# A change to a kernel

A Trainium2 kernel in raw Bass. Each change is traced through the code before it is run; then its result is given, and at the end why.

## The inputs

From the reference program:

~~~python
kernel_name = 'mk_lm_tower_d1_tok_ids768_r4_8b66a6'
~~~

The reference program's inputs, by name, type and shape:

~~~text
x: int32 [4, 512]
L0_tok_emb: float32 [8000, 192]
L0_tok_norm_w: float32 [2, 192]
L0_tok_in_proj_w: float32 [2, 192, 768]
L0_tok_conv_w: float32 [2, 384, 1, 4]
L0_tok_conv_b: float32 [2, 384]
L0_tok_x_proj_w: float32 [2, 384, 44]
L0_tok_dt_proj_w: float32 [2, 12, 384]
L0_tok_dt_proj_b: float32 [2, 384]
L0_tok_A_log: float32 [2, 384, 16]
L0_tok_D: float32 [2, 384]
L0_tok_out_proj_w: float32 [2, 384, 192]
L0_attn_ln_w: float32 [192]
L0_attn_ln_b: float32 [192]
L0_attn_W_in: float32 [13104, 192]
L0_attn_W_dt: float32 [384, 48]
L0_attn_conv_w: float32 [384, 4]
L0_attn_conv_b: float32 [384]
L0_attn_A_log: float32 [384, 16]
L0_attn_Dskip: float32 [384]
L0_attn_dt_bias: float32 [384]
L0_attn_norm_w: float32 [384]
L0_attn_W_res: float32 [384, 192]
L0_attn_W_out: float32 [192, 384]
L0_ffn_w_in: float32 [1024, 192]
L0_ffn_g_in: float32 [192]
L0_ffn_w_out: float32 [192, 512]
L0_ffn_g_out: float32 [512]
~~~

## The kernel

This version passes the check below. Parts that the changes do not touch are left out, as marked.

~~~python
import numpy as np
def build_program(nc, t, out):
    from contextlib import ExitStack
    import concourse.bass as bass
    from concourse import mybir
    f32, bf16, f16 = mybir.dt.float32, mybir.dt.bfloat16, mybir.dt.float16
    i32 = mybir.dt.int32
    ALU, ACT, AX = mybir.AluOpType, mybir.ActivationFunctionType, mybir.AxisListType
    ds = bass.ds
    P = 128
    SEQS, T = t["x"].shape
    VOCAB, DM = t["L0_tok_emb"].shape
    LAYERS, DI, NS = t["L0_tok_A_log"].shape
    K = t["L0_attn_conv_w"].shape[1]
    R = t["L0_tok_dt_proj_w"].shape[1]
    RM = t["L0_attn_W_dt"].shape[1]
    HID = t["L0_ffn_w_out"].shape[1]
    NC = DI // P
    TT = T // P
    HK = DM // 2
# ... lines 21 to 23 left out
    TILES = MIX_TILES + GROUPS * NS
# ... lines 25 to 27 left out
    with ctx:
        ctx.enter_context(nc.allow_non_contiguous_dma(reason="small parameters, one element per partition"))
        used = [0]
        def sb(name, shape, dt):
            n = int(np.prod(shape[1:])) * (4 if dt in (f32, i32) else 2)
            used[0] += (n + 31) // 32 * 32
            return ctx.enter_context(nc.sbuf_tensor(name, list(shape), dt))
        def sem(name):
            return ctx.enter_context(nc.semaphore(name))
        ps = ctx.enter_context(nc.psum_tensor("ps", [P, 8, 512], f32))
        C_BANK, XR_BANK, Z_BANK, DTP_BANK = (4, 7), (5, 6, 5), (6, 6, 6), (5, 6, 5)
        def bank(i, p0=0, p1=P, n=512):
            return ps[p0:p1, i, 0:n]
        h = sb("h", [P, SEQS * TT, DM], f32)
        ident = sb("ident", [P, P], f32)
        ident_b = sb("ident_b", [P, P], bf16)
        ones = sb("ones", [P, P], f32)
# ... lines 45 to 106 left out
        delta2 = sb("delta2", [P, 2, NC, T], f32)
        xdt2 = sb("xdt2", [P, 2, NC, T], f32)
        zs2 = sb("zs2", [P, 2, NC, T], f32)
        decay = sb("decay", [P, 2, NC, T], f32)
        dbu = sb("dbu", [P, 2, NC, T], f32)
        hs = sb("hs", [P, NC, T], f32)
        b_sb = sb("b_sb", [P, 2, T], f32)
        xr_pad = sb("xr_pad", [P, NC, K - 1 + T], f32)
        xc = sb("xc", [P, NC, T], f32)
        sp_e = sb("sp_e", [P, NC, T], f32)
        tokbuf = sb("tokbuf", [P, TT, 2 * P], f32)
        stat = sb("stat", [P, 64], f32)
        A_tok = sb("A_tok", [P, LAYERS, NC, NS], f32)
        cw_tok = sb("cw_tok", [P, LAYERS, NC, K], f32)
        cb_tok = sb("cb_tok", [P, LAYERS, NC], f32)
        D_tok = sb("D_tok", [P, LAYERS, NC], f32)
        dtb_tok = sb("dtb_tok", [P, LAYERS, NC], f32)
        nw_tok = sb("nw_tok", [HK, LAYERS, 2], f32)
        A_mix = sb("A_mix", [P, NC, NS], f32)
        cw_mix = sb("cw_mix", [P, NC, K], f32)
        cb_mix = sb("cb_mix", [P, NC], f32)
        D_mix = sb("D_mix", [P, NC], f32)
        dtb_mix = sb("dtb_mix", [P, NC], f32)
        nw_mix = sb("nw_mix", [P, NC], f32)
        lnp = sb("lnp", [P, 2, 2], f32)
        lnr = sb("lnr", [P, 2, DM], f32)
        sm = sb("sm", [P, 8], f32)
        rmax = sb("rmax", [P, TILES], f32)
        rinv = sb("rinv", [P, 2, NS], f32)
        rraw = sb("rraw", [P, NS], f32)
        scratch = sb("scratch", [P, 64], f32)
# ... lines 138 to 144 stand in the diff
        stages = [buf[:, :, :, :].rearrange("p a c t -> p (a c t)")[:, 0:NS * DM].rearrange("p (n k) -> p n k", n=NS) for buf in (decay, xdt2)]
        scaled_a = dbu[:, :, :, :].rearrange("p a c t -> p (a c t)")[:, 0:NS * P].rearrange("p (n k) -> p n k", n=NS)
        scaled_b = d2.rearrange("p a x -> p (a x)")[:, 0:NS * P].rearrange("p (n k) -> p n k", n=NS)
        delta_m, xdt_m, zs_m, y_m = delta2[:, 0], xdt2[:, 0], zs2[:, 0], zs2[:, 1]
        b_m = delta2[:, 1]
        splits = xdt2[:, 1].rearrange("p c t -> p (c t)").bitcast(f16).rearrange("p (a t) -> p a t", t=T)
        xh0, xl0, xh1, xl1 = splits[:, 0, :], splits[:, 1, :], splits[:, 2, :], splits[0:DM - P, 3, :]
        hlnT = sp_e
# ... lines 153 to 159 stand in the diff
            first = 4 * (k - 2) if isinstance(q, int) and q == 0 else q * NS - (NS - 2 * 4) + 4 * k
            return slice(first, first + n) if isinstance(first, int) else ds(first, n)
        def w_before(q, k):
            return 8 * q - 4 + 2 * k
        def w_groups(eng, body):
            body(0, 0)
            body(1, 1)
            with eng.Fori(0, GROUPS // 2 - 1) as i:
# ... lines 168 to 172 left out
        def s(name):
            if name not in S:
                S[name] = sem(name)
            return S[name]
# ... lines 177 to 181 left out
        def _(sp):
            def load(dst, src, name="par_loaded"):
                if name == "par_loaded":
                    loads[0] += 1
                sp.dma_start(dst, src).then_inc(s(name), 16)
            sp.wait_ge(s("xp_cleared"), 1)
            sp.dma_start(ids[:, :], t["x"].rearrange("b (j p) -> p (b j)", p=P)).then_inc(ids_loaded, 16)
            def tower_weights(it):
                lay = it // SEQS
                if not isinstance(it, int) or it > 0:
                    sp.wait_ge(s("z_done"), NC * it)
                load(in_w[:, :, :], t["L0_tok_in_proj_w"][ds(lay, 1), :, :].rearrange("l (a p) n -> p (l a) n", p=HK), "in_w_loaded")
                if not isinstance(it, int) or it > 0:
                    sp.wait_ge(s("dtp_done"), NC * it)
# ... lines 196 to 200 left out
                if not isinstance(it, int) or it > 0:
                    sp.wait_ge(s("out_done"), it)
                load(out_w[:, :, :], t["L0_tok_out_proj_w"][ds(lay, 1), :, :].rearrange("l (c p) n -> p (l c) n", p=P), "out_w_loaded")
            for l in range(LAYERS):
# ... lines 205 to 209 left out
                load(nw_tok[:, l], t["L0_tok_norm_w"][l].rearrange("(a p) -> p a", p=HK))
            tower_weights(0)
            load(A_mix[:, :, :], t["L0_attn_A_log"].rearrange("(c p) n -> p c n", p=P))
            load(cw_mix[:, :, :], t["L0_attn_conv_w"].rearrange("(c p) k -> p c k", p=P))
            for dst, name in ((cb_mix, "conv_b"), (D_mix, "Dskip"), (dtb_mix, "dt_bias"), (nw_mix, "norm_w")):
                load(dst[:, :], t["L0_attn_" + name].rearrange("(c p) -> p c", p=P))
            for k, name in enumerate(("L0_attn_ln_w", "L0_attn_ln_b")):
                col = t[name].rearrange("(k o) -> k o", o=1)
                load(lnp[:, 0, k:k + 1], col[0:P, :])
                load(lnp[0:DM - P, 1, k:k + 1], col[P:DM, :])
                load(lnp[DM - P:P, 1, k:k + 1], col[P:DM, :])
                load(lnr[:, k, :], t[name].rearrange("(o k) -> o k", o=1).to_broadcast([P, DM]))
            assert loads[0] == N_PAR
            with sp.Fori(1, ITS) as it:
                tower_weights(it)
            sp.wait_ge(s("stage_cleared"), 1)
            load(stages[0][:, 0:2 * NC, :], t["L0_attn_W_in"][0:2 * DI, :].rearrange("(a p) k -> p a k", p=P), "w_staged_even")
            load(stages[0][0:RM, 2 * NC, :], t["L0_attn_W_in"][2 * DI:2 * DI + RM, :], "w_staged_even")
            rows_bc = t["L0_attn_W_in"][2 * DI + RM:, :].rearrange("(g p n) k -> g p n k", p=P, n=NS)
            def stage_group(q, odd):
                if not isinstance(q, int) or q > 1:
                    sp.wait_ge(s("w_scaled"), w_before(q - 1, 0))
                load(stages[odd], rows_bc[ds(q - 1, 1)].rearrange("g p n k -> p (g n) k"), ("w_staged_even", "w_staged_odd")[odd])
            stage_group(1, 1)
            with sp.Fori(0, GROUPS // 2 - 1) as i:
                stage_group(2 * i + 2, 0)
                stage_group(2 * i + 3, 1)
            stage_group(GROUPS, 0)
            sp.wait_ge(s("w_scaled"), w_before(GROUPS, 0))
            load(stages[1][:, 0:NC, :], t["L0_attn_W_res"].rearrange("(c p) k -> p c k", p=P), "small_staged")
# ... lines 240 to 246 stand in the diff
            load(f_g2[:, :], t["L0_ffn_g_out"].rearrange("(o k) -> o k", o=1).to_broadcast([P, HID]), "f_loaded")
            with sp.Fori(0, SEQS) as b:
                sp.wait_ge(s("f_h_added"), b + 1)
                sp.dma_start(out[ds(b, 1)].rearrange("b (j p) k -> p (b j) k", p=P), h[:, ds(b * TT, TT), :]).then_inc(s("stored"), 16)
            sp.wait_ge(s("stored"), 16 * SEQS)
        @block.gpsimd
        def _(pool):
            g = nc.gpsimd
            def held():
                column[0] += 1
                g.tensor_tensor(scratch[:, column[0]:column[0] + 1], consts[:, 0:1], consts[:, 0:1], ALU.mult)
            g.memset(ident[:, :], 0.0)
            g.memset(sel, 0.0)
            pool.drain()
            g.affine_select(out=ident[:, :], in_=ident[:, :], compare_op=ALU.not_equal, fill=1.0,
# ... lines 262 to 266 left out
            g.memset(ones[:, :], 1.0).then_inc(s("consts_made"), 1)
            pool.wait_ge(s("ids_clamped"), 1)
            for j in range(SEQS * TT):
                g.indirect_dma_start(out=h[:, j, :], out_offset=None, in_=t["L0_tok_emb"][:, :],
                                     in_offset=bass.IndirectOffsetOnAxis(ap=ids[:, j:j + 1], axis=0)).then_inc(gathered, 16)
            def softplus_sum(nx):
                pool.wait_ge(s("sp_logs"), nx + 1)
                g.tensor_tensor(sp_r, sp_l, sp_r, ALU.add).then_inc(s("sp_summed"), 1)
            def xdt_product(nx, par):
                pool.drain()
                pool.wait_ge(s("delta_ready"), nx + 1)
                held()
                g.tensor_tensor(xdt2[:, 0].rearrange("p c t -> p (c t)"), d_flat(par), u_flat(par), ALU.mult).then_inc(s("xdt_ready"), 1)
# ... lines 280 to 284 left out
            def unit(it, n):
# ... lines 286 to 288 left out
                g.tensor_tensor(dbu[:, n % 2], xdt2[:, 0], b_sb[:, n % 2:n % 2 + 1, :].to_broadcast([P, NC, T]), ALU.mult)\
# ... lines 290 to 294 left out
            with pool.Fori(0, ITS - 1) as it:
# ... lines 296 to 305 left out
            def scale_group(q, odd):
                pool.wait_ge(s("w_rowmax"), q + 1)
                for k in w_steps(q):
# ... lines 309 to 312 left out
                    inv = rinv[:, odd, rows].rearrange("p (n o) -> p n o", o=1)
                    g.tensor_tensor(scaled_a[:, put, :], stages[odd][:, rows, 0:P], inv.to_broadcast([P, 4, P]), ALU.mult)
                    for k0 in (0, DM - P):
                        last = g.tensor_tensor(scaled_b[:, put, k0:k0 + DM - P], stages[odd][:, rows, P:DM], inv.to_broadcast([P, 4, DM - P]), ALU.mult)
# ... lines 317 to 324 stand in the diff
                        pool.wait_ge(s("m_b_copied"), NC * (NS * b + n) + c + 1)
                        if n >= 2 and c == 0:
                            pool.wait_ge(s("m_scan_done"), NS * b + n - 1)
                        g.tensor_tensor(dbu[:, n % 2, c, :], xdt_m[:, c, :], b_m[:, c, :], ALU.mult).then_inc(s("m_dbu_done"), 1)
            def tile_of(buf, b, j):
                return buf[:, ds(b * TT + j, 1), :].rearrange("p a k -> p (a k)")
            with pool.Fori(0, SEQS) as b:
                for j in range(TT):
                    pool.wait_ge(s("f_y_ready"), TT * b + j + 1)
                    held()
                    g.tensor_tensor(tile_of(f_yg, b, j), f_y[:, j, :], f_g2, ALU.mult).then_inc(s("f_yg_ready"), 1)
        @block.scalar
        def _(act):
            A = nc.scalar.activation
            def held():
                column[0] += 1
                A(scratch[:, column[0]:column[0] + 1], consts[:, 0:1], ACT.Copy)
            act.wait_ge(s("A_clamped"), 1)
            A(A_tok[:, :, :, :], A_tok[:, :, :, :], ACT.Exp)
            A(A_mix[:, :, :], A_mix[:, :, :], ACT.Exp).then_inc(s("A_exp"), 1)
            act.wait_ge(gathered, 16 * SEQS * TT)
            xn = tokbuf
            def p0(nx, b):
                for j in range(TT):
                    A(xn[:, j, 0:DM], h[:, ds(b * TT + j, 1), :].rearrange("p a k -> p (a k)"), ACT.Square, accum_out=stat[:, j:j + 1])
                act.drain()
                A(stat[:, 4:8], stat[:, 0:4], ACT.Sqrt, bias=eps5, scale=1.0 / DM).then_inc(s("rms_rooted"), 1)
            def p1(nx, b):
                act.wait_ge(s("rms_inv"), nx + 1)
                held()
                for j in range(TT):
                    last = A(xn[:, j, 0:DM], h[:, ds(b * TT + j, 1), :].rearrange("p a k -> p (a k)"), ACT.Copy, scale=stat[:, 8 + j:9 + j])
# ... lines 357 to 363 left out
            def p3(nx, c):
                act.wait_ge(s("xr_done"), NC * nx + c + 1)
                A(xr_pad[:, c, K - 1:], bank(XR_BANK[c]), ACT.Copy).then_inc(s("xr_copied"), 1)
            def p4(nx, par, c):
                act.wait_ge(s("z_done"), NC * nx + c + 1)
                held()
                A(zs2[:, ds(par, 1), c, :].rearrange("p a t -> p (a t)"), bank(Z_BANK[c]), ACT.Copy).then_inc(s("z_copied"), 1)
            def silu_u(nx, par):
                act.wait_ge(s("conv_done"), nx + 1)
                held()
                A(u2[:, ds(par, 1), :].rearrange("p a t -> p (a t)"), xc[:, :, :].rearrange("p c t -> p (c t)"), ACT.Silu).then_inc(s("u_ready"), 1)
            def silu_z(par):
                z = zs2[:, ds(par, 1), :, :].rearrange("p a c t -> p (a c t)")
                A(z, z, ACT.Silu).then_inc(s("zs_ready"), 1)
            def p5(nx, par):
                act.wait_ge(s("bc_done"), nx + 1)
                held()
                A(pieces[:, ds(par, 1), :].rearrange("p a t -> p (a t)"), bank(5), ACT.Copy).then_inc(s("pieces_high"), 1)
                A(dtT, bank(5, 0, R), ACT.Copy).then_inc(s("dt_copied"), 1)
            def p6(nx, lay, chunks):
                for c in chunks:
                    act.wait_ge(s("dtp_done"), NC * nx + c + 1)
                    held()
                    bias = dtb_tok[:, ds(lay, 1), c]
                    A(sp_e[:, c, :], bank(DTP_BANK[c]), ACT.Abs, bias=bias)
                    A(sp_r[:, c, :], bank(DTP_BANK[c]), ACT.Relu, bias=bias).then_inc(s("dtp_copied"), 1)
# ... lines 390 to 394 left out
                A(sp_l, sp_e[:, :, :], ACT.Ln, bias=1.0).then_inc(s("sp_logs"), 1)
            def unit(it, par, lay, n):
# ... lines 397 to 401 left out
                A(b_sb[:, n % 2, :], bank(3), ACT.Copy).then_inc(s("b_copied"), 1)
                for c in range(NC):
                    last = A(decay[:, n % 2, c, 1:], delta2[:, ds(par, 1), c, 1:].rearrange("p a t -> p (a t)"), ACT.Exp,
                             scale=A_tok[:, ds(lay, 1), c, n])
                last.then_inc(s("decay_ready"), 1)
            def exp_and_ln():
                nc.scalar.preload_act_table_set("natural_log_exp_and_others")
# ... lines 409 to 418 left out
            with act.Fori(0, ITS - 1) as it:
                nx = it + 1
                b, lay, par, nl, npar = (it + 1) & (SEQS - 1), it // SEQS, it & 1, (it + 1) // SEQS, (it + 1) & 1
# ... lines 422 to 425 left out
                for n in range(2, NS):
# ... lines 427 to 436 left out
                    if n == 9:
# ... lines 438 to 440 left out
                        exp_and_ln()
# ... lines 442 to 456 left out
            def high_parts(q, odd):
                for k in w_steps(q):
                    for i, W in enumerate((WA, WC)):
                        act.wait_ge(s("w_turned"), w_before(q, k) + i + 1)
# ... lines 461 to 497 stand in the diff
                        act.wait_ge(s("m_scan_done"), NS * b + n - 1)
                    for c in range(NC):
                        last = A(decay[:, n % 2, c, 1:], delta_m[:, c, 1:], ACT.Exp, scale=A_mix[:, c, n:n + 1])
                    last.then_inc(s("m_decay_ready"), 1)
                for n in range(NS):
                    decays(n)
                    for c in range(NC):
                        i = NC * (NS * b + n) + c
                        act.wait_ge(s("m_b_done"), i + 1)
                        if n >= 1:
# ... lines 508 to 517 stand in the diff
            A(f_w2T, ps[:, 4:6, 0:2 * DM].rearrange("p a (b n) -> p a b n", b=2), ACT.Copy).then_inc(s("f_wT_ready"), 1)
            act.wait_ge(s("f_stats"), 1)
            A(f_root, f_mv[:, :, 1], ACT.Sqrt, bias=eps5).then_inc(s("f_root1"), 1)
            act.wait_ge(s("f_ms_ready"), 1)
            A(f_root, f_ms, ACT.Sqrt, bias=eps6).then_inc(s("f_root2"), 1)
            for b in range(SEQS):
                act.wait_ge(s("f_turned"), b + 1)
                A(f_xT[:, :, b * T:(b + 1) * T], ps[0:HK, 2 * b:2 * b + 2, :], ACT.Identity, bias=unround[0:HK]).then_inc(s("f_xT_ready"), 1)
            def silu_gate(b, j):
                act.wait_ge(s("f_up_done"), TT * b + j + 1)
                held()
                A(f_s[:, j, :], bank(2 * j + 1), ACT.Silu, scale=f_dq[:, ds(b * TT + j, 1)]).then_inc(s("f_silu"), 1)
            def square(b, j):
                act.wait_ge(s("f_y_ready"), TT * b + j + 1)
                held()
                A(f_s[:, j, :], f_y[:, j, :], ACT.Square, accum_out=f_ss[:, ds(b * TT + j, 1)])
            with act.Fori(0, SEQS) as b:
# ... lines 535 to 540 left out
            A(f_root3, f_ss, ACT.Sqrt, bias=eps6, scale=1.0 / HID).then_inc(s("f_root3"), 1)
            act.wait_ge(s("f_qs2_ready"), 1)
            def quantise(b, j):
                tile = f_yg[:, ds(b * TT + j, 1), :].rearrange("p a k -> p (a k)")
                A(tile, tile, ACT.Identity, scale=f_qs2[:, ds(b * TT + j, 1)], bias=toround).then_inc(s("f_y_rounded"), 1)
            with act.Fori(0, SEQS) as b:
                quantise(b, 0)
                quantise(b, 1)
                for j in range(TT):
# ... lines 550 to 552 left out
                    A(f_yT[:, j, :], bank(j), ACT.Identity, bias=unround).then_inc(s("f_yT_ready"), 1)
        @block.vector
        def _(dve):
# ... lines 556 to 566 left out
            v.tensor_scalar(neg[:, :], idf[:, :], 0.0, float(VOCAB), ALU.is_lt, ALU.mult)
            dve.drain()
            v.tensor_tensor(idf[:, :], idf[:, :], neg[:, :], ALU.add)
# ... lines 570 to 579 left out
            v.tensor_scalar(sm[:, 2:3], sm[:, 0:1], 14.0, None, ALU.mult)
            dve.drain()
            v.tensor_tensor(sm[:, 3:4], sm[:, 2:3], sm[:, 1:2], ALU.add)
            dve.drain()
            v.tensor_scalar(sm[:, 4:5], sm[:, 3:4], 1.0 / 16, TINY, ALU.mult, ALU.max)
            dve.drain()
            v.reciprocal(sm[:, 5:6], sm[:, 4:5])
            dve.drain()
            v.tensor_scalar(lnp[:, :, :], lnp[:, :, :], sm[:, 5:6], None, ALU.mult)
            dve.wait_ge(s("A_exp"), 1)
            v.tensor_scalar(A_tok[:, :, :, :], A_tok[:, :, :, :], -1.0, None, ALU.mult)
            v.tensor_scalar(A_mix[:, :, :], A_mix[:, :, :], -1.0, None, ALU.mult)
            dve.wait_ge(s("ident_made"), 1)
            v.tensor_copy(ident_b[:, :], ident[:, :]).then_inc(s("h_added"), 1)
            dve.drain().then_inc(s("h_added"), 1)
            def flat(buf, par):
                return buf[:, ds(par, 1), :, :].rearrange("p a c t -> p (a c t)")
# ... lines 597 to 613 stand in the diff
                v.tensor_tensor(r1[64:P, :], bank(5, 64, P), pc[64:P, :], ALU.subtract)
                dve.drain()
                v.tensor_copy(pc[64:P, :], r1[64:P, :])
                dve.drain()
                v.tensor_tensor(pc[96:P, :], r1[96:P, :], pc[96:P, :], ALU.subtract).then_inc(s("pieces_ready"), 1)
            def p7(nx, par):
                dve.wait_ge(s("sp_logs"), nx + 1)
                v.tensor_scalar(xc[:, :, :], sp_e[:, :, :], 1.0, -1.0, ALU.add, ALU.add)
                dve.drain()
                v.tensor_tensor(xc[:, :, :], sp_e[:, :, :], xc[:, :, :], ALU.subtract)
                dve.drain()
                dve.wait_ge(s("sp_summed"), nx + 1)
                v.tensor_tensor(flat(delta2, par), sp_r.rearrange("p c t -> p (c t)"), xc[:, :, :].rearrange("p c t -> p (c t)"), ALU.add).then_inc(s("delta_ready"), 1)
            def unit(it, n):
# ... lines 628 to 630 left out
                v.tensor_tensor_scan(hs[:, :, :].rearrange("p c t -> p (c t)"),
                                     decay[:, n % 2].rearrange("p c t -> p (c t)"),
                                     dbu[:, n % 2].rearrange("p c t -> p (c t)"), 0.0, ALU.mult, ALU.add).then_inc(s("scan_done"), 1)
# ... lines 634 to 637 left out
                cb = C_BANK[n % 2]
                v.tensor_tensor(prod[:, n % 2], hs[:, :, :], ps[:, cb:cb + 1, :].to_broadcast([P, NC, T]), ALU.mult).then_inc(s("c_used"), 1)
            def gate(it, lay, par):
# ... lines 641 to 643 left out
                for c in range(NC):
                    v.scalar_tensor_tensor(xc[:, c, :], uu[:, c, :], D_tok[:, ds(lay, 1), c], bank(c), ALU.mult, ALU.add)
                dve.drain()
                v.tensor_tensor(xc[:, :, :], xc[:, :, :], zs2[:, ds(par, 1), :, :].rearrange("p a c t -> p (a c) t"), ALU.mult).then_inc(s("gated"), 1)
            def add_out(name, hb, value_sem, value, b0):
                dve.wait_ge(s(value_sem), value)
                hv = hb.rearrange("p (a j) k -> p a j k", a=2)
                v.tensor_tensor(hv, hv, ps[:, b0:b0 + 2, 0:2 * DM].rearrange("p a (j k) -> p a j k", j=2), ALU.add).then_inc(s(name), 1)
            def hseq(b):
                return h[:, ds(b * TT, TT), :]
# ... lines 654 to 657 left out
            with dve.Fori(0, ITS - 1) as it:
                nx, b, lay, par, nl, npar = it + 1, it & (SEQS - 1), it // SEQS, it & 1, (it + 1) // SEQS, (it + 1) & 1
# ... lines 660 to 677 left out
            add_out("h_added", hseq(SEQS - 1), "out_done", ITS, 5)
            dve.drain()
            v.memset(rmax[:, :], 1.0)
            v.memset(stages[0][:, 2 * NC:MIX_TILES, :], 0.0).then_inc(s("stage_cleared"), 1)
            dve.drain()
            def row_maxima(q, odd):
# ... lines 684 to 686 left out
                v.tensor_reduce(rraw[:, 0:n], stages[odd][:, 0:n, :], AX.X, ALU.max, apply_absolute_value=True)
# ... lines 688 to 690 left out
                v.tensor_scalar(rmax[:, w_tiles(q, w_steps(q)[0], n)], rraw[:, 0:n], sm[:, 4:5], None, ALU.mult)
                v.reciprocal(rinv[:, odd, 0:n], rraw[:, 0:n]).then_inc(s("w_rowmax"), 1)
            def low_parts(q):
                for k in w_steps(q):
                    done = w_before(q, k)
                    for i, (hi, lo, p0) in enumerate(((WA, WB, 0), (WC, WC, 64))):
                        dve.wait_ge(s("w_high"), done + i + 1)
                        hi_part, lo_part = (W[p0:P, w_tiles(q, k), :].rearrange("p a o -> p (a o)") for W in (hi, lo))
                        v.tensor_tensor(lo_part, bank(2 * k + i, p0, P), hi_part, ALU.subtract).then_inc(s("w_low"), 1)
            def scale_ahead(q, odd):
                if not (isinstance(q, int) and q == GROUPS):
                    row_maxima(q + 1, 1 - odd)
                low_parts(q)
            row_maxima(0, 0)
            w_groups(dve, scale_ahead)
# ... lines 706 to 755 stand in the diff
                    dve.wait_ge(s("m_dbu_done"), NC * (NS * b + n + 1))
                    v.tensor_tensor_scan(hs[:, :, :].rearrange("p c t -> p (c t)"),
                                         decay[:, n % 2].rearrange("p c t -> p (c t)"),
                                         dbu[:, n % 2].rearrange("p c t -> p (c t)"), 0.0, ALU.mult, ALU.add).then_inc(s("m_scan_done"), 1)
                    dve.drain()
                    for c in range(NC):
                        tile = MIX_TILES + (NC + c) * NS + n
                        dve.wait_ge(s("m_c_done"), NC * (NS * b + n) + c + 1)
                        v.scalar_tensor_tensor(hs[:, c, :], bank(3 + c), rmax[:, tile:tile + 1], hs[:, c, :], ALU.mult, ALU.mult).then_inc(s("m_c_used"), 1)
# ... lines 765 to 781 stand in the diff
            v.memset(f_w[:, 1:2], 0.0)
            dve.drain()
            v.tensor_reduce(f_w[0:HK, 1:2], f_w2.rearrange("p a k -> p (a k)"), AX.X, ALU.add, apply_absolute_value=True).then_inc(s("f_wsums"), 1)
            with dve.Fori(0, SEQS) as b:
                for j in range(TT):
                    v.bn_stats(f_bn[:, j, :], h[:, ds(b * TT + j, 1), :].rearrange("p a k -> p (a k)"))
                dve.drain()
                for j in range(TT):
                    v.bn_aggr(f_ag[:, j, :], f_bn[:, j, :])
# ... lines 791 to 795 left out
            for i, count in ((0, 2 * HID * DM), (1, HID * DM)):
                v.tensor_scalar(f_w[:, 2 + i:3 + i], ps[:, 6, i:i + 1], 1.0 / count, 1e-5, ALU.mult, ALU.max)
            dve.drain()
            v.reciprocal(f_w[:, 4:6], f_w[:, 2:4])
            dve.drain()
            weights = ((f_q1, f_w1, 0, P), (f_q2, f_w2, 1, HK))
            for q, w, i, n in weights:
                v.tensor_scalar(q, w, f_w[0:n, 4 + i:5 + i], 1.0, ALU.mult, ALU.min)
            dve.drain()
            for q, w, i, n in weights:
                v.tensor_scalar(q, q, -1.0, ROUND, ALU.max, ALU.add)
            dve.drain()
            for q, w, i, n in weights:
                v.tensor_scalar(q, q, ROUND, None, ALU.subtract)
            dve.drain().then_inc(s("f_ternary"), 1)
            dve.wait_ge(s("f_root1"), 1)
            v.reciprocal(f_rstd, f_root)
# ... lines 813 to 815 left out
            v.tensor_tensor(f_ms, f_ms, f_rstd, ALU.mult).then_inc(s("f_ms_ready"), 1)
# ... lines 817 to 868 left out
            def add_down(b, j):
                hj = h[:, ds(b * TT + j, 1), :].rearrange("p a k -> p (a k)")
# ... lines 871 to 881 left out
        def _(pe):
            mm, tr = nc.tensor.matmul, nc.tensor.transpose
# ... lines 884 to 889 left out
            def in_proj(nx, half, c):
# ... lines 891 to 894 left out
                if half == 0 and c == 2:
                    pe.wait_ge(s("xr_copied"), NC * nx + 1)
                if half == 1 and c == 0:
                    pe.wait_ge(s("xr_copied"), NC * nx + 2)
# ... lines 899 to 904 left out
            def bc_proj(nx, par):
                pe.wait_ge(s("u_ready"), nx + 1)
                pe.wait_ge(s("xr_copied"), NC * (nx + 1))
# ... lines 908 to 912 left out
            def delta_proj(nx, c):
# ... lines 914 to 920 left out
                mm(bank(DTP_BANK[c]), dt_w[:, c * P:(c + 1) * P], dtT, start=True, stop=True).then_inc(s("dtp_done"), 1)
# ... lines 922 to 928 left out
            def spread_b(it, par, n):
                if n >= 1:
                    pe.wait_ge(s("b_copied"), NS * it + n)
                mm(bank(3), sel[:, n, :], pieces_of(par), start=True, stop=True).then_inc(s("b_spread"), 1)
            def spread_c(it, par, n):
                if n >= 2:
                    pe.wait_ge(s("c_used"), NS * it + n - 1)
                mm(bank(C_BANK[n % 2]), sel[:, NS + n, :], pieces_of(par), start=True, stop=True).then_inc(s("c_spread"), 1)
# ... lines 937 to 949 left out
            def project_out(src, w, name, b0):
                for j in range(TT):
                    for c in range(NC):
                        last = mm(ps[:, b0 + j // 2, (j % 2) * DM:(j % 2 + 1) * DM], src[:, c, j * P:(j + 1) * P], w[:, c, :], start=c == 0, stop=c == NC - 1)
                last.then_inc(s(name), 1)
# ... lines 955 to 1019 left out
            def turn(q, odd):
                for k in w_steps(q):
                    pe.wait_ge(s("w_scaled"), w_before(q, k) + 2)
                    if not isinstance(q, int) or w_before(q - 1, k) >= 0:
                        pe.wait_ge(s("w_low"), w_before(q - 1, k) + 2)
                    for i, part_ in enumerate((scaled_a, scaled_b)):
                        for r in range(4):
                            last = tr(bank(2 * k + i)[:, r * P:(r + 1) * P], part_[:, 4 * k + r, :], ident[:, :])
                        last.then_inc(s("w_turned"), 1)
# ... lines 1029 to 1037 stand in the diff
                    tr(ps[:, 2 + c, a * HK:(a + 1) * HK], wo[:, a, c * P:(c + 1) * P], ident[0:HK, 0:HK])
            for c in range(NC):
# ... lines 1040 to 1068 stand in the diff
                        if n >= 1:
                            pe.wait_ge(s("m_b_copied"), i - NC + 1)
                        wide(bank(c), MIX_TILES + c * NS + n).then_inc(s("m_b_done"), 1)
                def c_rows(n):
                    for c in range(NC):
                        i = NC * (NS * b + n) + c
# ... lines 1075 to 1097 stand in the diff
            pe.wait_ge(s("f_ternary"), 1)
            for a in range(2):
                for r in range(2 * HID // P):
                    tr(ps[0:HK, 2 * a + r // 4, (r % 4) * P:(r % 4 + 1) * P], f_q1[:, r, a * HK:(a + 1) * HK], ident[:, :])
            for r in range(HID // P):
                for a in range(2):
                    last = tr(ps[:, 4 + r // 2, (r % 2) * DM + a * HK:(r % 2) * DM + (a + 1) * HK], f_q2[:, a, r * P:(r + 1) * P], ident[0:HK, 0:HK])
            last.then_inc(s("f_wT_psum"), 1)
            pe.wait_ge(s("f_wT_ready"), 1)
            for b in range(SEQS):
                pe.wait_ge(s("f_q_ready"), b + 1)
                for a in range(2):
                    for j in range(TT):
                        last = tr(ps[0:HK, 2 * b + a, j * P:(j + 1) * P], f_x[:, b * TT + j, a * HK:(a + 1) * HK], ident[:, :])
                last.then_inc(s("f_turned"), 1)
            pe.wait_ge(s("f_xT_ready"), SEQS)
            with pe.Fori(0, SEQS) as b:
                for j in range(TT):
                    pe.wait_ge(s("f_bank_free"), TT * b + j + 1)
                    for half in range(2):
                        for a in range(2):
                            last = mm(bank(2 * j + half), f_xT[:, a, ds((b * TT + j) * P, P)], f_w1T[:, a, half * HID:(half + 1) * HID], start=a == 0, stop=a == 1)
                    last.then_inc(s("f_up_done"), 1)
            def turn_y(b, j):
                pe.wait_ge(s("f_yq_ready"), TT * b + j + 1)
                for r in range(HID // P):
                    last = tr(bank(j)[:, r * P:(r + 1) * P], f_y[:, j, r * P:(r + 1) * P], ident[:, :])
                last.then_inc(s("f_y_turned"), 1)
            def down(b, j):
                pe.wait_ge(s("f_yT_ready"), TT * b + j + 1)
                for r in range(HID // P):
                    last = mm(bank(4 + j, n=DM), f_yT[:, j, r * P:(r + 1) * P], f_w2T[:, r, :], start=r == 0, stop=r == HID // P - 1)
# ... lines 1130 to 1142 left out
    for name, value in inputs.items():
# ... lines 1144 to 1150 left out
~~~

## The check

Each version is built for the chip and then run in the instruction-level simulator with its race detector on. The run must end, and the outputs must be finite and agree with the reference within bounds. A version can fail by a data race, a semaphore race, a deadlock, NaN or inf, wrong values, a read of memory that it has not written, or a refusal by the build. The simulator fills memory that was never written with NaN and refuses most reads of bytes that still belong to an earlier tile.

## Change 1, to the kernel above

~~~diff
--- before.py
+++ after.py
@@ -138,7 +138,7 @@
         column = [-1]
         consts = sb("consts", [P, 4], f32)
         eps5, eps6, unround, toround = (consts[:, i:i + 1] for i in range(4))
-        wresT = sb("wresT", [HK, 2, DI], f32)
+        wcomb = sb("wcomb", [HK, 2, DM], f32)
         wdtT = sb("wdtT", [RM, DI], f32)
         woutT = sb("woutT", [P, NC, DM], f32)
         d2 = delta2[:, :, :, :].rearrange("p a c t -> p a (c t)")
@@ -153,7 +153,8 @@
         dthT = sp_e[0:RM, 2, :]
         hln = b_sb[:, :, :].rearrange("p a t -> p (a t)")[:, 0:TT * DM].rearrange("p (j k) -> p j k", j=TT)
         xnf, e_m, r_m, l_m = hs[:, 0:2, :], dbu[:, 0], dbu[:, 1], hs[:, :, :]
-        sq_m, rt_m, rinv_m = dbu[:, 0], dbu[:, 1, 0, :], dbu[:, 1, 1, :]
+        sq_m = dbu[:, 0]
+        M_DTP_BANK, M_Z_BANK = (3, 7, 2), (0, 1, 6)
         def w_steps(q):
             return range(2, 4) if isinstance(q, int) and q == 0 else range(4)
         def w_tiles(q, k, n=4):
@@ -240,7 +241,7 @@
             load(stages[1][0:HK, NC:NC + 4, :].rearrange("p a k -> p (a k)").rearrange("p (a n) -> p a n", a=2),
                  t["L0_attn_W_out"].rearrange("(a p) n -> p a n", p=HK), "small_staged")
             load(stages[1][:, NC + 4, 0:NC * RM].rearrange("p (c r) -> p c r", c=NC), t["L0_attn_W_dt"].rearrange("(c p) r -> p c r", p=P), "small_staged")
-            sp.wait_ge(s("m_res_done"), SEQS)
+            sp.wait_ge(s("m_out_done"), SEQS)
             load(f_w1[:, :, :], t["L0_ffn_w_in"].rearrange("(a p) k -> p a k", p=P), "f_loaded")
             load(f_w2[:, :, :], t["L0_ffn_w_out"].rearrange("(a p) n -> p a n", p=HK), "f_loaded")
             load(f_g1[:, :], t["L0_ffn_g_in"].rearrange("(o k) -> o k", o=1).to_broadcast([P, DM]), "f_loaded")
@@ -317,8 +318,16 @@
                     last.then_inc(s("w_scaled"), 2)
             w_groups(pool, scale_group)
             with pool.Fori(0, SEQS) as b:
+                c = NC - 1
+                pool.wait_ge(s("m_u_copied"), NC * (b + 1))
+                g.tensor_scalar(xc[:, c, :], xr_pad[:, c, K - 1:], cw_mix[:, c, K - 1:K], cb_mix[:, c:c + 1], ALU.mult, ALU.add)
+                for k in range(K - 2, -1, -1):
+                    pool.drain()
+                    last = g.scalar_tensor_tensor(xc[:, c, :], xr_pad[:, c, k:k + T], cw_mix[:, c, k:k + 1], xc[:, c, :], ALU.mult, ALU.add)
+                last.then_inc(s("m_conv_tail"), 1)
+                pool.drain()
                 pool.wait_ge(s("m_delta_ready"), b + 1)
-                g.tensor_tensor(xdt_m, delta_m, xc[:, :, :], ALU.mult).then_inc(s("m_xdt_ready"), 1)
+                g.tensor_tensor(xdt_m, delta_m, xc[:, :, :], ALU.mult)
                 pool.drain()
                 for n in range(NS):
                     for c in range(NC):
@@ -461,37 +470,46 @@
                         A(W[:, w_tiles(q, k), :].rearrange("p a o -> p (a o)"), bank(2 * k + i), ACT.Copy).then_inc(s("w_high"), 1)
             w_groups(act, high_parts)
             act.wait_ge(s("small_turned"), 1)
-            A(wresT[:, :, :], ps[0:HK, 0:2, 0:DI], ACT.Copy)
             A(woutT[:, :, :], ps[:, 2:5, 0:DM], ACT.Copy)
             A(wdtT[:, :], ps[0:RM, 5, 0:DI], ACT.Copy).then_inc(s("small_copied"), 1)
+            act.wait_ge(s("m_combined"), 1)
+            A(wcomb[:, :, :], bank(0, 0, HK, 2 * DM).rearrange("p (a k) -> p a k", a=2), ACT.Copy)
+            for c in range(NC):
+                last = A(woutT[:, c, :], woutT[:, c, :], ACT.Copy, scale=nw_mix[:, c:c + 1])
+            last.then_inc(s("m_weights_ready"), 1)
+            def m_roots(nb):
+                act.wait_ge(s("m_stats1"), nb + 1)
+                A(stat[:, 40:44], stat[:, 33:41:2], ACT.Sqrt, bias=eps5).then_inc(s("m_root1"), 1)
+                act.wait_ge(s("m_stats2"), nb + 1)
+                A(stat[:, 40:44], stat[:, 48:52], ACT.Sqrt, bias=eps5).then_inc(s("m_root2"), 1)
+            m_roots(0)
             with act.Fori(0, SEQS) as b:
-                act.wait_ge(s("m_stats1"), b + 1)
-                A(stat[:, 40:44], stat[:, 33:41:2], ACT.Sqrt, bias=eps5).then_inc(s("m_root1"), 1)
-                act.wait_ge(s("m_stats2"), b + 1)
-                A(stat[:, 40:44], stat[:, 33:41:2], ACT.Sqrt, bias=eps5).then_inc(s("m_root2"), 1)
+                exp_and_ln()
                 act.wait_ge(s("m_turned"), b + 1)
-                A(hlnT[0:HK, 0:2, :], ps[0:HK, 0:2, :], ACT.Copy)
                 for a in range(2):
                     A(xnf[:, a, :], bank(2 + a), ACT.Identity, scale=lnp[:, a, 0:1], bias=lnp[:, a, 1:2])
                 act.drain()
                 A(xh0, xnf[:, 0, :], ACT.Copy)
                 A(xh1, xnf[:, 1, :], ACT.Copy).then_inc(s("m_high"), 1)
+                act.wait_ge(s("m_hln_turned"), b + 1)
+                A(hlnT[0:HK, 0:2, :], ps[0:HK, 0:2, :], ACT.Copy).then_inc(s("m_hlnT_ready"), 1)
+                act.wait_ge(s("m_dth_done"), b + 1)
+                A(dthT, bank(2, 0, RM), ACT.Copy, scale=rmax[0:RM, 2 * NC:2 * NC + 1]).then_inc(s("m_dth_copied"), 1)
                 for c in range(NC):
                     act.wait_ge(s("m_u_done"), NC * b + c + 1)
                     A(xr_pad[:, c, K - 1:], bank(4 + c), ACT.Copy, scale=rmax[:, NC + c:NC + c + 1]).then_inc(s("m_u_copied"), 1)
-                act.wait_ge(s("m_z_done"), b + 1)
                 for c in range(NC):
-                    A(zs_m[:, c, :], bank((7, 0, 1)[c]), ACT.Silu, scale=rmax[:, c:c + 1])
-                A(dthT, bank(2, 0, RM), ACT.Copy, scale=rmax[0:RM, 2 * NC:2 * NC + 1]).then_inc(s("m_dth_copied"), 1)
-                act.wait_ge(s("m_dtp_done"), b + 1)
-                for c in range(NC):
+                    act.wait_ge(s("m_dtp_done"), NC * b + c + 1)
                     bias = dtb_mix[:, c:c + 1]
-                    A(e_m[:, c, :], bank(3 + c), ACT.Abs, bias=bias)
-                    A(r_m[:, c, :], bank(3 + c), ACT.Relu, bias=bias)
+                    A(e_m[:, c, :], bank(M_DTP_BANK[c]), ACT.Abs, bias=bias)
+                    A(r_m[:, c, :], bank(M_DTP_BANK[c]), ACT.Relu, bias=bias).then_inc(s("m_dtp_copied"), 1)
                 act.drain()
-                A(e_m, e_m, ACT.Exp, scale=-1.0)
+                A(e_m, e_m, ACT.Exp, scale=-1.0).then_inc(s("m_exps"), 1)
                 act.drain()
                 A(l_m, e_m, ACT.Ln, bias=1.0).then_inc(s("m_logs"), 1)
+                for c in range(NC):
+                    act.wait_ge(s("m_z_done"), NC * b + c + 1)
+                    A(zs_m[:, c, :], bank(M_Z_BANK[c]), ACT.Copy, scale=rmax[:, c:c + 1]).then_inc(s("m_z_copied"), 1)
                 act.wait_ge(s("m_delta_ready"), b + 1)
                 def decays(n):
                     if n >= 2:
@@ -508,10 +526,13 @@
                             act.wait_ge(s("m_dbu_done"), i - NC + 1)
                         tile = MIX_TILES + c * NS + n
                         A(b_m[:, c, :], bank(c), ACT.Copy, scale=rmax[:, tile:tile + 1]).then_inc(s("m_b_copied"), 1)
+                act.drain()
+                A(zs_m, zs_m, ACT.Silu).then_inc(s("m_zs_ready"), 1)
                 act.wait_ge(s("m_gated"), b + 1)
                 A(sq_m, hs[:, :, :], ACT.Square).then_inc(s("m_squared"), 1)
+                m_roots(b + 1)
                 act.wait_ge(s("m_mean_done"), b + 1)
-                A(rt_m, bank(6), ACT.Sqrt, bias=eps6, scale=1.0 / DI).then_inc(s("m_root3"), 1)
+                A(stat[:, 52:56], bank(5, n=TT), ACT.Sqrt, bias=eps6, scale=1.0 / DI).then_inc(s("m_root3"), 1)
             act.wait_ge(s("f_wT_psum"), 1)
             for a in range(2):
                 A(f_w1T[:, a, :], ps[0:HK, 2 * a:2 * a + 2, :].rearrange("p a b -> p (a b)"), ACT.Copy)
@@ -597,17 +618,17 @@
             def p1(nx):
                 dve.wait_ge(s("rms_rooted"), nx + 1)
                 v.reciprocal(stat[:, 8:12], stat[:, 4:8]).then_inc(s("rms_inv"), 1)
-            def conv(cw, cb, name, value):
-                for c in range(NC):
+            def conv(chunks, cw, cb, copied, value):
+                dve.wait_ge(s(copied), value)
+                for c in range(chunks):
                     v.tensor_scalar(xc[:, c, :], xr_pad[:, c, K - 1:], cw(c, K - 1), cb(c), ALU.mult, ALU.add)
                 for k in range(K - 2, -1, -1):
                     dve.drain()
-                    for c in range(NC):
+                    for c in range(chunks):
                         last = v.scalar_tensor_tensor(xc[:, c, :], xr_pad[:, c, k:k + T], cw(c, k), xc[:, c, :], ALU.mult, ALU.add)
-                last.then_inc(s(name), 1)
+                return last
             def p4(nx, lay):
-                dve.wait_ge(s("xr_copied"), NC * (nx + 1))
-                conv(lambda c, k: cw_tok[:, ds(lay, 1), c, k], lambda c: cb_tok[:, ds(lay, 1), c], "conv_done", nx)
+                conv(NC, lambda c, k: cw_tok[:, ds(lay, 1), c, k], lambda c: cb_tok[:, ds(lay, 1), c], "xr_copied", NC * (nx + 1)).then_inc(s("conv_done"), 1)
             def p6(nx, par):
                 pc = pieces[:, ds(par, 1), :].rearrange("p a t -> p (a t)")
                 dve.wait_ge(s("pieces_high"), nx + 1)
@@ -706,50 +727,55 @@
             dve.wait_ge(s("small_copied"), 1)
             v.memset(decay[:, :, :, 0:1], 0.0)
             dve.drain()
-            def layer_stats(src):
-                for j in range(TT):
-                    v.bn_stats(stat[:, 6 * j:6 * j + 6], src(j))
-                dve.drain()
-                for j in range(TT):
-                    last = v.bn_aggr(stat[:, 32 + 2 * j:34 + 2 * j], stat[:, 6 * j:6 * j + 6])
-                return last
-            with dve.Fori(0, SEQS) as b:
+            def normalise(nb, b):
                 def hj(j):
                     return h[:, ds(b * TT + j, 1), :].rearrange("p a k -> p (a k)")
-                layer_stats(hj).then_inc(s("m_stats1"), 1)
-                dve.wait_ge(s("m_root1"), b + 1)
+                variance = stat[:, 33:41:2]
+                for j in range(TT):
+                    v.bn_stats(stat[:, 6 * j:6 * j + 6], hj(j))
+                dve.drain()
+                for j in range(TT):
+                    last = v.bn_aggr(stat[:, 32 + 2 * j:34 + 2 * j], stat[:, 6 * j:6 * j + 6])
+                last.then_inc(s("m_stats1"), 1)
+                dve.wait_ge(s("m_root1"), nb + 1)
                 v.reciprocal(stat[:, 44:48], stat[:, 40:44])
                 dve.drain()
+                v.tensor_tensor(stat[:, 48:52], variance, stat[:, 44:48], ALU.mult)
+                dve.drain()
+                v.tensor_tensor(stat[:, 48:52], stat[:, 48:52], stat[:, 44:48], ALU.mult).then_inc(s("m_stats2"), 1)
                 for j in range(TT):
                     v.tensor_scalar(hln[:, j, :], hj(j), stat[:, 32 + 2 * j:33 + 2 * j], stat[:, 44 + j:45 + j], ALU.subtract, ALU.mult)
                 dve.drain()
-                layer_stats(lambda j: hln[:, j, :]).then_inc(s("m_stats2"), 1)
-                dve.wait_ge(s("m_root2"), b + 1)
-                v.reciprocal(stat[:, 44:48], stat[:, 40:44])
+                dve.wait_ge(s("m_root2"), nb + 1)
+                v.reciprocal(stat[:, 40:44], stat[:, 40:44])
                 dve.drain()
                 for j in range(TT):
                     for d0, s0, w in ((0, 0, DM), (DM, P, DM - P)):
-                        last = v.tensor_scalar(tokbuf[:, j, d0:d0 + w], hln[:, j, s0:s0 + w], stat[:, 32 + 2 * j:33 + 2 * j], stat[:, 44 + j:45 + j],
-                                               ALU.subtract, ALU.mult)
+                        last = v.tensor_scalar(tokbuf[:, j, d0:d0 + w], hln[:, j, s0:s0 + w], stat[:, 40 + j:41 + j], None, ALU.mult)
                 last.then_inc(s("m_xhat_ready"), 1)
+            normalise(0, 0)
+            with dve.Fori(0, SEQS) as b:
                 dve.wait_ge(s("m_high"), b + 1)
                 v.tensor_tensor(xl0, xnf[:, 0, :], xh0, ALU.subtract)
                 v.tensor_tensor(xl1, xnf[0:DM - P, 1, :], xh1[0:DM - P, :], ALU.subtract).then_inc(s("m_low"), 1)
-                dve.wait_ge(s("m_u_copied"), NC * (b + 1))
-                conv(lambda c, k: cw_mix[:, c, k:k + 1], lambda c: cb_mix[:, c:c + 1], "m_conv_done", b)
-                dve.drain()
+                conv(NC - 1, lambda c, k: cw_mix[:, c, k:k + 1], lambda c: cb_mix[:, c:c + 1], "m_u_copied", NC * b + NC - 1)
+                dve.wait_ge(s("m_exps"), b + 1)
+                v.tensor_scalar(delta_m, e_m, 1.0, -1.0, ALU.add, ALU.add)
+                dve.drain()
+                v.tensor_tensor(delta_m, e_m, delta_m, ALU.subtract)
+                dve.drain()
+                v.tensor_tensor(delta_m, r_m, delta_m, ALU.add)
+                dve.drain()
+                dve.wait_ge(s("m_logs"), b + 1)
+                v.tensor_tensor(delta_m, l_m, delta_m, ALU.add)
+                dve.drain()
+                v.tensor_scalar(delta_m, delta_m, 0.0001, 1.0, ALU.max, ALU.min).then_inc(s("m_delta_ready"), 1)
+                dve.wait_ge(s("m_res_done"), b + 1)
+                hv = hseq(b).rearrange("p (a j) k -> p a j k", a=2)
+                v.tensor_tensor(hv, hv, ps[:, 4:6, 0:2 * DM].rearrange("p a (j k) -> p a j k", j=2), ALU.add).then_inc(s("m_res_added"), 1)
+                dve.wait_ge(s("m_conv_tail"), b + 1)
                 for c in range(NC):
                     v.tensor_scalar(y_m[:, c, :], xc[:, c, :], D_mix[:, c:c + 1], None, ALU.mult)
-                dve.wait_ge(s("m_logs"), b + 1)
-                v.tensor_scalar(delta_m, e_m, 1.0, -1.0, ALU.add, ALU.add)
-                dve.drain()
-                v.tensor_tensor(delta_m, e_m, delta_m, ALU.subtract)
-                dve.drain()
-                v.tensor_tensor(delta_m, l_m, delta_m, ALU.add)
-                dve.drain()
-                v.tensor_tensor(delta_m, r_m, delta_m, ALU.add)
-                dve.drain()
-                v.tensor_scalar(delta_m, delta_m, 0.0001, 1.0, ALU.max, ALU.min).then_inc(s("m_delta_ready"), 1)
                 for n in range(NS):
                     dve.drain()
                     dve.wait_ge(s("m_decay_ready"), NS * b + n + 1)
@@ -765,17 +791,17 @@
                     dve.drain()
                     v.tensor_tensor(y_m, y_m, hs[:, :, :], ALU.add)
                 dve.drain()
+                dve.wait_ge(s("m_zs_ready"), b + 1)
                 v.tensor_tensor(hs[:, :, :], y_m, zs_m, ALU.mult).then_inc(s("m_gated"), 1)
-                dve.drain()
+                normalise(b + 1, (b + 1) & (SEQS - 1))
                 dve.wait_ge(s("m_root3"), b + 1)
-                v.reciprocal(rinv_m, rt_m)
-                for c in range(NC):
-                    dve.drain()
-                    v.scalar_tensor_tensor(hs[:, c, :], hs[:, c, :], nw_mix[:, c:c + 1], rinv_m, ALU.mult, ALU.mult)
-                dve.drain()
-                dve.wait_ge(s("m_res_done"), b + 1)
-                v.tensor_tensor(hs[:, :, :], hs[:, :, :], ps[:, 3:6, :], ALU.add).then_inc(s("m_mixed"), 1)
-                add_out("m_h_added", hseq(b), "m_out_done", b + 1, 0)
+                v.reciprocal(stat[:, 56:60], stat[:, 52:56])
+                dve.drain()
+                dve.wait_ge(s("m_out_done"), b + 1)
+                for j in range(TT):
+                    hj = h[:, ds(b * TT + j, 1), :].rearrange("p a k -> p (a k)")
+                    last = v.scalar_tensor_tensor(hj, ps[:, 6 + j // 2, (j % 2) * DM:(j % 2 + 1) * DM], stat[:, 56 + j:57 + j], hj, ALU.mult, ALU.add)
+                last.then_inc(s("m_h_added"), 1)
                 dve.drain()
             dve.wait_ge(s("f_loaded"), 64)
             v.tensor_reduce(f_w[:, 0:1], f_w1.rearrange("p a k -> p (a k)"), AX.X, ALU.add, apply_absolute_value=True)
@@ -1029,9 +1055,6 @@
             w_groups(pe, turn)
             pe.wait_ge(s("small_staged"), 16 * 3)
             pe.wait_ge(s("w_low"), w_before(GROUPS + 1, 0))
-            for c in range(NC):
-                for a in range(2):
-                    tr(ps[0:HK, a, c * P:(c + 1) * P], stages[1][:, c, a * HK:(a + 1) * HK], ident[:, :])
             wo = stages[1][0:HK, NC:NC + 4, :].rearrange("p a k -> p (a k)").rearrange("p (a n) -> p a n", a=2)
             for c in range(NC):
                 for a in range(2):
@@ -1040,29 +1063,44 @@
                 last = tr(ps[0:RM, 5, c * P:(c + 1) * P], stages[1][:, NC + 4, c * RM:(c + 1) * RM], ident[:, :])
             last.then_inc(s("small_turned"), 1)
             pe.wait_ge(s("small_copied"), 1)
+            for a in range(2):
+                for c in range(NC):
+                    last = mm(bank(0, 0, HK)[:, a * DM:(a + 1) * DM], stages[1][:, c, a * HK:(a + 1) * HK], woutT[:, c, :], start=c == 0, stop=c == NC - 1)
+            last.then_inc(s("m_combined"), 1)
+            pe.wait_ge(s("m_weights_ready"), 1)
             def wide(out_ap, tile, m=P):
                 mm(out_ap, WA[:, tile, 0:m], xh0, start=True, stop=False)
                 mm(out_ap, WA[:, tile, 0:m], xl0, start=False, stop=False)
                 mm(out_ap, WB[:, tile, 0:m], xh0, start=False, stop=False)
                 mm(out_ap, WC[:, tile, 0:m], xh1, start=False, stop=False)
                 return mm(out_ap, WC[0:DM - P, tile, 0:m], xl1, start=False, stop=True)
+            def turn_tokens(nb):
+                pe.wait_ge(s("m_xhat_ready"), nb + 1)
+                for a in range(2):
+                    for j in range(TT):
+                        last = tr(bank(2 + a)[:, j * P:(j + 1) * P], tokbuf[:, j, a * P:(a + 1) * P], ident[:, :])
+                last.then_inc(s("m_turned"), 1)
+                for a in range(2):
+                    for j in range(TT):
+                        last = tr(ps[0:HK, a, j * P:(j + 1) * P], hln[:, j, a * HK:(a + 1) * HK], ident[:, :])
+                last.then_inc(s("m_hln_turned"), 1)
+            turn_tokens(0)
             with pe.Fori(0, SEQS) as b:
-                pe.wait_ge(s("m_xhat_ready"), b + 1)
-                for j in range(TT):
-                    for a in range(2):
-                        tr(ps[0:HK, a, j * P:(j + 1) * P], hln[:, j, a * HK:(a + 1) * HK], ident[:, :])
-                        last = tr(ps[:, 2 + a, j * P:(j + 1) * P], tokbuf[:, j, a * P:(a + 1) * P], ident[:, :])
-                last.then_inc(s("m_turned"), 1)
                 pe.wait_ge(s("m_low"), b + 1)
+                wide(bank(2, 0, RM), 2 * NC, RM).then_inc(s("m_dth_done"), 1)
                 for c in range(NC):
                     wide(bank(4 + c), NC + c).then_inc(s("m_u_done"), 1)
-                for c in range(NC):
-                    wide(bank((7, 0, 1)[c]), c)
-                wide(bank(2, 0, RM), 2 * NC, RM).then_inc(s("m_z_done"), 1)
                 pe.wait_ge(s("m_dth_copied"), b + 1)
                 for c in range(NC):
-                    last = mm(bank(3 + c), wdtT[:, c * P:(c + 1) * P], dthT, start=True, stop=True)
-                last.then_inc(s("m_dtp_done"), 1)
+                    mm(bank(M_DTP_BANK[c]), wdtT[:, c * P:(c + 1) * P], dthT, start=True, stop=True).then_inc(s("m_dtp_done"), 1)
+                pe.wait_ge(s("m_hlnT_ready"), b + 1)
+                pe.wait_ge(s("m_u_copied"), NC * (b + 1))
+                for c in range(NC):
+                    wide(bank(M_Z_BANK[c]), c).then_inc(s("m_z_done"), 1)
+                for j in range(TT):
+                    for a in range(2):
+                        last = mm(ps[:, 4 + j // 2, (j % 2) * DM:(j % 2 + 1) * DM], hlnT[0:HK, a, j * P:(j + 1) * P], wcomb[:, a, :], start=a == 0, stop=a == 1)
+                last.then_inc(s("m_res_done"), 1)
                 def b_rows(n):
                     for c in range(NC):
                         i = NC * (NS * b + n) + c
@@ -1075,23 +1113,23 @@
                         if n >= 1:
                             pe.wait_ge(s("m_c_used"), i - NC + 1)
                         wide(bank(3 + c), MIX_TILES + (NC + c) * NS + n).then_inc(s("m_c_done"), 1)
+                pe.wait_ge(s("m_dtp_copied"), NC * (b + 1))
+                pe.wait_ge(s("m_z_copied"), NC * (b + 1))
                 b_rows(0)
-                pe.wait_ge(s("m_logs"), b + 1)
                 for n in range(NS):
                     if n + 1 < NS:
                         b_rows(n + 1)
+                    if n == 0:
+                        pe.wait_ge(s("m_res_added"), b + 1)
                     c_rows(n)
+                pe.wait_ge(s("m_gated"), b + 1)
+                project_out(hs, woutT, "m_out_done", 6)
                 pe.wait_ge(s("m_squared"), b + 1)
-                for c in range(NC):
-                    last = mm(bank(6), ones[:, :], sq_m[:, c, :], start=c == 0, stop=c == NC - 1)
+                for j in range(TT):
+                    for c in range(NC):
+                        last = mm(bank(5)[:, j:j + 1], sq_m[:, c, j * P:(j + 1) * P], ones[:, 0:1], start=c == 0, stop=c == NC - 1)
                 last.then_inc(s("m_mean_done"), 1)
-                pe.wait_ge(s("m_c_used"), NC * NS * (b + 1))
-                for c in range(NC):
-                    for a in range(2):
-                        last = mm(bank(3 + c), wresT[:, a, c * P:(c + 1) * P], hlnT[0:HK, a, :], start=a == 0, stop=a == 1)
-                last.then_inc(s("m_res_done"), 1)
-                pe.wait_ge(s("m_mixed"), b + 1)
-                project_out(hs, woutT, "m_out_done", 0)
+                turn_tokens(b + 1)
                 pe.wait_ge(s("m_h_added"), b + 1)
             pe.wait_ge(s("f_wsums"), 1)
             mm(ps[:, 6, 0:2], ones[:, :], f_w[:, 0:2], start=True, stop=True).then_inc(s("f_wmean"), 1)
~~~

### Trace

1. Diff by hunk.
- Allocation: `wresT [HK,2,DI]` becomes `wcomb [HK,2,DM]`.
- Aliases: `rt_m` and `rinv_m` go; `M_DTP_BANK=(3,7,2)` and `M_Z_BANK=(0,1,6)` arrive.
- sp: the FFN loads are gated on `m_out_done`.
- pool: the conv of chunk 2 moves here (`m_conv_tail`); `m_xdt_ready` goes.
- act: `wcomb` copy, `woutT` scaled by `nw_mix`, `m_roots`, finer semaphores, late Silu, root3 into `stat[:,52:56]`.
- dve: `conv(chunks,...)`, `normalise`, early residual add, per-token scaling in the final add.
- pe: `m_combined`, `turn_tokens`, new bank order, mean in bank 5, projection in banks 6 and 7.

2. Space and shapes. From `b0 + j // 2`, `(j % 2) * DM` and the (0,DM),(DM,P) pieces, numbers such as DM=192, HK=96, DI=384, T=512, TT=4, NC=3, NS=16 are consistent. `wcomb` takes 1536 bytes per partition against 3072, so space shrinks. The highest `stat` column is 59 of 64: bn 0:24, aggr 32:40, roots 40:44, inverse 44:48, second variance 48:52, root3 52:56, inverse 56:60. None overlap.

3. Is the algebra kept? The old result was (g·nw·r + res)·Wout. Now r multiplies a token row after projection with `woutT` scaled by nw per di partition, and res·Wout becomes hln·`wcomb`. `wcomb` contracts `stages[1][:, c, a*HK:...]` with unscaled `woutT`: act scales only after `act.wait_ge(s("m_combined"), 1)`, and PE proceeds after `m_weights_ready`. The mean uses `sq_m[:, c, j*P:...]` as stationary and a ones column, giving one sum per token on partitions, which matches `stat[:, 56 + j:57 + j]`. The second layer norm drops its mean, which is rounding only after the first subtraction, and takes variance·rstd². Values agree up to rounding.

4. Are the staged bytes alive for `m_combined`? stages[1] is `xdt2`; `memset(decay...)` touches stages[0]. The first later writers are act's `xh0` (xdt2[:,1]), after act's own `m_combined` wait, and pool's `xdt_m`, after `m_delta_ready`. Bank 0 had its readers finished by `pe.wait_ge(s("w_low"), w_before(GROUPS + 1, 0))`. Closed.

5. PSUM, trip b=0. `turn_tokens(0)` fills 2,3 and then 0,1; `m_weights_ready` follows act's read of bank 0. Act reads 2,3, then gives `m_high`; dve gives `m_low`; only then does PE write bank 2 (dth). u goes to 4,5,6. The dtp banks 3,7,2 come after `m_dth_copied`; bank 3 was released by `m_high`. z in 0,1,6 waits `m_hlnT_ready` and `m_u_copied` 3. The residual in 4,5 is covered by that same u wait. `b_rows(0)` in 0,1,2 waits `m_dtp_copied` 3 and `m_z_copied` 3. `c_rows(0)` in 3,4,5 waits `m_res_added` 1.

6. PSUM, end of a trip. `m_gated` follows every dve read of 3..5 and, through the dbu chain, every act read of 0..2. Projection into 6,7 follows the z and dtp copies. The mean goes to bank 5, already released by dve. Each column's `start` clears bits in the whole bank, but the Trainium skill's PSUM page says only the bits, not the data, and earlier columns are complete. `turn_tokens(b+1)` writes 0..3 while act reads 5 and dve reads 6,7. Next-trip u in 5 and 6 waits `m_h_added`, which follows `m_root3`. No shared bank is left unordered.

7. Does anything cycle? PE waits `m_low`, which needs act's `m_high`, which needs the already issued turn. Act's `m_hln_turned`, `m_dth_done` and `m_u_done` are all produced without a wait on later act work. dve gives `m_delta_ready` before waiting `m_res_done`; PE produces the residual before any dve-dependent wait. PE's n=0 order is `b_rows(0)`, `b_rows(1)`, `m_res_added`, `c_rows(0)`; `b_rows(1)` needs act's copy of n=0, which needs `m_delta_ready`. It runs.

8. Tail waits. After gating, act squares, then serves `m_roots(b+1)`; dve's `normalise` needs only those roots. PE projects, takes the mean after `m_squared`, then waits `m_xhat_ready`. dve waits `m_root3` after giving xhat. For the last b the index wraps to `(b+1) & (SEQS-1)` = 0, finite data, and the extra turn is consumed by nobody but is followed by `m_h_added`. No cycle.

9. SBUF aliases. `hs` holds xnf, l_m, the scan and the gated value. l_m is written after `m_dtp_done`, which follows `m_low`, so dve's xnf reads are over. Next xnf waits `m_turned`, issued after `project_out`; the TensorE page says matmuls complete in order. `dbu[:,0]` serves e_m, scan input and sq_m: pool starts after `m_delta_ready`, itself after `m_logs`; the next e_m follows PE's mean. `hln` and `tokbuf` are rewritten after their turns, ordered through `m_high` and `m_logs`.

10. Conv split. Pool waits `NC * (b + 1)` u copies and drains between taps; the GPSIMD page makes a Pool read of another core's partitions need a wait, but each tap stays on its own partitions. dve waits `NC * b + 2` for chunks 0 and 1. Pool's `xdt_m` reads chunks 0,1 after `m_delta_ready`, later on dve and past drains. dve reads chunk 2 after `m_conv_tail`. The next `xr_pad` write needs `m_u_done` after `m_h_added`, later than both readers.

11. Are `g.tensor_scalar` and `g.scalar_tensor_tensor` legal on pool? All operands are fp32 SBUF, with no PSUM; the two pointer scalars share a dtype. The Trainium skill does not say whether this engine takes scalar_tensor_tensor, so a refusal by the build stays possible.

12. Removed names: `m_xdt_ready`, `m_conv_done` and `m_mixed` have no printed wait remaining. `zs_m` is copied, drained, put through Silu, and dve waits `m_zs_ready`. `stat[:,40:44]`: the next root1 comes after `m_stats1`, past dve's reads.

13. FFN loads start at `m_out_done` SEQS, while dve may still write `hln`/`tokbuf` and PE may still turn them. The places of `f_w1` and its companions lie in lines left out. All wide products, which read WA/WB/WC, are finished by then.

14. Nothing found fails on the printed lines. The riskiest accesses are the reuse of banks 4 and 5 for the residual, closed by `m_u_copied` before and `m_res_added` after, and the pool conv, closed by `m_conv_tail`. Residual doubts are the pool opcode and the hidden FFN aliases. The forecast is that the version passes.

Verdict before the run: it passes the check (chance of passing: 79 in 100).

### Result

The version was refused by the build.

~~~text
ValueError: I-564: Engine Pool is invalid for TensorScalarPtr instruction. Must be DVE. A scalar_tensor_tensor runs only on the Vector engine (DVE), and the compiler refuses the program. Use nc.vector.scalar_tensor_tensor
  line 1187, in kernel: build_program(nc, views, out)
  line 253, in build_program: @block.gpsimd
  line 326, in _: last = g.scalar_tensor_tensor(xc[:, c, :], xr_pad[:, c, k:k + T], cw_mix[:, c, k:k + 1], xc[:, c, :], ALU.mult, ALU.add)
~~~

## Trying a fix

Step 11 found this. The message names `scalar_tensor_tensor` in Pool's chunk 2 convolution; the `tensor_scalar` above it was let through. The repair must keep `m_conv_tail` on Pool, so each tap becomes a product into idle `xdt_m[:, c, :]`, a drain and a `tensor_tensor` add.

~~~diff
--- before.py
+++ after.py
@@ -324,5 +324,7 @@
                 for k in range(K - 2, -1, -1):
                     pool.drain()
-                    last = g.scalar_tensor_tensor(xc[:, c, :], xr_pad[:, c, k:k + T], cw_mix[:, c, k:k + 1], xc[:, c, :], ALU.mult, ALU.add)
+                    g.tensor_scalar(xdt_m[:, c, :], xr_pad[:, c, k:k + T], cw_mix[:, c, k:k + 1], None, ALU.mult)
+                    pool.drain()
+                    last = g.tensor_tensor(xc[:, c, :], xc[:, c, :], xdt_m[:, c, :], ALU.add)
                 last.then_inc(s("m_conv_tail"), 1)
                 pool.drain()
~~~

Pool's convolution keeps only `tensor_scalar` and `tensor_tensor`. The new risk is the borrowed `xdt_m` chunk: at trip 0 its staged bytes were last read before `m_combined`, and later its previous reads precede `m_h_added`, both ahead of the awaited `m_u_copied`. Drains stand on both sides of each product. No space is added. Faults that the refusal hid, such as races or the aliases in left-out lines, weigh most. Chance of passing: 75 in 100.

The patched version passed the check.

The run confirms that this `tensor_scalar` and `tensor_tensor` pair builds on Pool and that `xdt_m[:, c, :]` is free there; the patched version was not run on a chip. The patch cures the fault and keeps the tail convolution on Pool. It gives up the one-instruction tap, adding one instruction and one drain per tap. Handing chunk 2 back to `conv` on the Vector engine would also build, but would undo that move.

## Why change 1 failed

A `scalar_tensor_tensor` is taken by the Vector engine alone; operands in SBUF, matching dtypes and correct waits do not make it legal elsewhere. The rule comes from the build's message. Before the change `conv` ran the same taps for all NC chunks through `v`, on the engine that takes them.

On a chip. The build refuses this version, so no program exists and nothing reaches a chip.

The trace in hindsight. Step 11 reached the exact place. It checked memory and scalar dtypes, raised the question of the opcode and let the doubt rest; step 14 named "the pool opcode" as residual and forecast a pass. An engine-legality question was left without an answer and counted as small.

The printed code gave a strong hint: every printed `scalar_tensor_tensor` of the kernel before the change is on `v`, while the printed Pool arithmetic is `g.tensor_tensor`, plus `g.memset` and `g.affine_select`. A `scalar_tensor_tensor` on `g` was therefore new to the printed kernel and deserved most of the weight. Such absence is a warning, not proof; the rule itself had to be known.

Step 10 traced the tail convolution's waits, and step 14 counted it among the riskiest accesses, closed by `m_conv_tail`; those waits do not enter into the refusal. One sentence of step 7 is false: PE does wait on the Vector engine before it produces the residual, at `pe.wait_ge(s("m_low"), b + 1)`. The Vector engine gives `m_low` before it waits for `m_res_done`, so no cycle follows. The run showed no second fault, and the patched version keeps the bank and semaphore plan that the steps traced.

To carry over. When a change moves work to another engine, check each moved instruction by name against what that engine takes, before its waits. A `scalar_tensor_tensor` is refused on Pool; `tensor_scalar` followed by `tensor_tensor` was accepted there.
